# A change to a kernel

A Trainium2 kernel in raw Bass. Each change is traced through the code before it is run; then its result is given, and at the end why.

## The kernel

This version passes the check below. Parts that the changes do not touch are left out, as marked.

~~~python
from contextlib import ExitStack
import numpy as np
import concourse.bass as bass
from concourse import mybir
F32 = mybir.dt.float32
BF16 = mybir.dt.bfloat16
I32 = mybir.dt.int32
U32 = mybir.dt.uint32
U8 = mybir.dt.uint8
ACT = mybir.ActivationFunctionType
ALU = mybir.AluOpType
AX = mybir.AxisListType
P = 128
D = 256
C = D // P
H = 16
DH = D // H
HC = P // DH
TG = 4
GT = TG * P
# ... lines 21 to 23 left out
def ge(eng, sem, value):
    if isinstance(value, (int, np.integer)) and value <= 0:
        return
    eng.wait_ge(sem, value)
# ... lines 28 to 30 left out
    def __init__(self, nc, ctx, phase):
        self.nc, self.ctx, self.phase, self.sems = nc, ctx, phase, []
        ctx.callback(self.clear)
    def sb(self, name, shape, dt=F32):
        return self.ctx.enter_context(self.nc.sbuf_tensor(f"{self.phase}_{name}", shape, dt))
    def bank(self, name, dt=F32):
        width = 512 if dt == F32 else 1024
        return self.ctx.enter_context(self.nc.psum_tensor(f"{self.phase}_{name}", [P, width], dt))
    def sem(self, name):
        self.sems.append(self.ctx.enter_context(self.nc.semaphore(f"{self.phase}_{name}")))
        return self.sems[-1]
# ... lines 42 to 45 left out
            def _(pool):
                first = 0
                for i in range(1, len(numbers) + 1):
                    if i == len(numbers) or numbers[i] != numbers[i - 1] + 1:
                        pool.sem_clear(range(numbers[first], numbers[i - 1] + 1))
                        first = i
def bcast(ap, axis, count):
    ap = ap.unsqueeze(axis)
    shape = list(ap.shape)
    shape[axis] = count
# ... lines 56 to 58 left out
def rows(vector, partitions=P):
    return vector.partition_broadcast(partitions)
class Evacuations:
    def __init__(self, ops, before, job_base, bases):
        self.names, self.jobs = [x[:2] for x in ops], [x[2] for x in ops]
        self.names_before, self.before = [x[:2] for x in before], [x[2] for x in before]
        self.job_base, self.bases = job_base, bases
# ... lines 66 to 80 left out
def settle(eng, sh):
    eng.sem_inc(sh.settled, 1)
def build_constants(nc, sh, ctx):
    m = Memory(nc, ctx, "const")
    sh.ident = m.sb("ident", [P, P])
    sh.ident_bf = m.sb("ident_bf", [P, P], BF16)
    sh.power = m.sb("power", [P, TG])
    made, copied = m.sem("made"), m.sem("copied")
    loaded = m.sem("loaded")
    sh.settled = m.sem("settled")
    sh.pool_dma_sems = [ctx.enter_context(nc.semaphore(f"pool_dma{i}")) for i in range(POOL_DMA_SEMS)]
    with nc.Block() as block:
        @block.gpsimd
        def _(pool):
            nc.gpsimd.memset(sh.ident[:], 0.0).then_inc(made, 1)
            pool.wait_ge(made, 1)
            nc.gpsimd.memset(sh.power[:], -0.5)
            nc.gpsimd.affine_select(out=sh.ident[:], in_=sh.ident[:], compare_op=ALU.not_equal, fill=1.0,
                                    base=0, pattern=[[-1, P]], channel_multiplier=1).then_inc(made, 1)
        @block.vector
        def _(dve):
            dve.wait_ge(made, 2)
            nc.vector.tensor_copy(sh.ident_bf[:], sh.ident[:]).then_inc(copied, 1)
        @block.sync
        def _(sp):
            sp.dma_start(sh.X[:, :, :], sh.x_dram.rearrange("b t d -> t b d")).then_inc(loaded, 16)
            sp.wait_ge(loaded, 16)
# ... lines 108 to 121 left out
        stats = m.sb("stats", [P, TG, 6])
        moments = m.sb("moments", [P, TG, 2])
        veps = m.sb("veps", [P, TG])
        rstd = m.sb("rstd", [P, TG])
        ln = m.sb("ln", [P, 2, TG, D])
        lnT = m.sb("lnT", [P, C, GT])
# ... lines 128 to 147 left out
        tbank = [m.bank(f"t{i}") for i in range(2)]
        vbank = [m.bank(f"v{i}") for i in range(2)]
        jbank = [m.bank(f"j{i}") for i in range(2)]
        w_in = m.sem("w_in")
        zeroed = m.sem("zeroed")
        ctx_in, mask_dma, v_in = m.sem("ctx_in"), m.sem("mask_dma"), m.sem("v_in")
        bn_done, stats_done, veps_done, rstd_done = m.sem("bn"), m.sem("stats"), m.sem("veps"), m.sem("rstd")
        ln_done, best_done, mask_done = m.sem("ln"), m.sem("best"), m.sem("mask")
# ... lines 156 to 160 left out
        t_done, eT_done, av_done = m.sem("t"), m.sem("eT"), m.sem("av")
# ... lines 162 to 176 left out
        middle = []
# ... lines 178 to 185 left out
        prologue = [("STATS", 0, None, 0), ("LN", 0, None, 0)] + proj
        first = [x for x in middle if x[3] == 0]
        last = [x for x in middle if x[0] not in front]
# ... lines 189 to 219 left out
        block = ctx.enter_context(nc.Block())
# ... lines 221 to 285 left out
                        nc.gpsimd.tensor_scalar(veps[:, :], moments[:, :, 1], cfg["eps"], None, ALU.add)\
# ... lines 287 to 346 left out
                            lnop = nc.vector.tensor_scalar(ln[:, np_, b, :], cfg["src"][:, bass.ds(n * TG + b, 1), :]
                                                           .rearrange("p o d -> p (o d)"), moments[:, b, 0:1],
                                                           rstd[:, b:b + 1], ALU.subtract, ALU.mult)
# ... lines 350 to 547 left out
class Chain:
    def __init__(self, eng, sem, start, per):
        self.eng, self.sem, self.start, self.per = eng, sem, start, per
    def group(self, g):
        self.base, self.k = (0 if isinstance(g, int) and g < 0 else self.start + g * self.per), 0
    def link(self, ins):
        self.k += 1
        ins.then_inc(self.sem, 1)
        self.eng.wait_ge(self.sem, self.base + self.k)
def run_groups(eng, emit, G, prologue, middle, last):
    emit(-1, 1, prologue)
    emit(0, 0, middle)
    with eng.Fori(0, (G - 2) // 2) as t:
        emit(t * 2 + 1, 1, middle)
        emit(t * 2 + 2, 0, middle)
    emit(G - 1, 1, last)
def tile_of(stream, t):
    return stream[:, bass.ds(t, 1), :].rearrange("p o d -> p (o d)")
def ffn(nc, sh, name, G, cfg):
    with ExitStack() as ctx:
        m = Memory(nc, ctx, name)
        affine, post = cfg["affine"], cfg["post"]
        F = cfg["F"]
        NF = F // P
        resident = cfg.get("resident")
        w1 = resident[0] if resident else m.sb("w1", [P, C, F])
        w2 = resident[1] if resident else m.sb("w2", [P, NF, D])
        b1 = m.sb("b1", [P, NF])
        b2 = m.sb("b2", [P, D])
        vec = {}
        for k, src in (("g", affine and affine[0]), ("b", affine and affine[1]),
                       ("pg", post and post[0]), ("pb", post and post[1])):
            if src is not None:
                vec[k] = (m.sb(k, [P, D]), src)
        stats = m.sb("stats", [P, TG, 6])
        moments = m.sb("moments", [P, TG, 2])
        veps, rstd = m.sb("veps", [P, TG]), m.sb("rstd", [P, TG])
        pmoments = m.sb("pmoments", [P, TG, 2])
        pveps, prstd = m.sb("pveps", [P, TG]), m.sb("prstd", [P, TG])
        ln = m.sb("ln", [P, 2, TG, D])
        lnT = m.sb("lnT", [P, 2, C, GT])
        hT = m.sb("hT", [P, 4, GT])
        y = m.sb("y", [P, TG, D])
        hbank = [m.bank(f"h{i}") for i in range(2)]
        ybank = [m.bank(f"y{i}") for i in range(TG)]
        tbank = [m.bank(f"t{i}") for i in range(C)]
        w_in = m.sem("w_in")
        stats_done, veps_done, rstd_done, ln_done = m.sem("stats"), m.sem("veps"), m.sem("rstd"), m.sem("ln")
        pstats_done, pveps_done, prstd_done = m.sem("pstats"), m.sem("pveps"), m.sem("prstd")
        chain_sem = m.sem("chain")
        t_done, lnT_done = m.sem("t"), m.sem("lnT")
        h_done, act_done, y_done, out_done = m.sem("h"), m.sem("act"), m.sem("y"), m.sem("out")
# ... lines 600 to 609 left out
        prologue = [("STATS",), ("LN",), ("lnT", 0), ("lnT", 1)]
        middle, last = schedule(True), schedule(False)
        loads = (0 if resident else 2) + 2 + len(vec)
        block = ctx.enter_context(nc.Block())
        @block.sync
        def _(sp):
            if not resident:
                sp.dma_start(w1[:, :, :], cfg["w1"].rearrange("(c p) n -> p c n", p=P)).then_inc(w_in, 16)
                sp.dma_start(w2[:, :, :], cfg["w2"].rearrange("(c p) n -> p c n", p=P)).then_inc(w_in, 16)
            sp.dma_start(b1[:, :], column(cfg["b1"]), allow_slow_non_contiguous=True).then_inc(w_in, 16)
            sp.dma_start(b2[:, :], rows(cfg["b2"])).then_inc(w_in, 16)
            for dst, src in vec.values():
                sp.dma_start(dst[:, :], rows(src)).then_inc(w_in, 16)
# ... lines 623 to 630 left out
                        nc.gpsimd.tensor_scalar(veps[:, :], moments[:, :, 1], cfg["eps"], None, ALU.add)\
# ... lines 632 to 643 left out
        def _(dve):
# ... lines 645 to 648 left out
            def emit(g, par, ops):
# ... lines 650 to 652 left out
                for op in ops:
                    if op[0] == "STATS":
                        for b in range(TG):
                            bn = nc.vector.bn_stats(stats[:, b, :], tile_of(cfg["src"], n * TG + b))
# ... lines 657 to 664 left out
                            lnop = nc.vector.tensor_scalar(ln[:, np_, b, :], tile_of(cfg["src"], n * TG + b),
                                                           moments[:, b, 0:1], rstd[:, b:b + 1], ALU.subtract, ALU.mult)
# ... lines 667 to 672 left out
                    if op[0] == "OUT":
                        dve.wait_ge(y_done, (g + 1) * NF)
                        for b in range(TG):
                            add = nc.vector.tensor_tensor(y[:, b, :], ybank[b][:, 0:D], b2[:, :], ALU.add)
# ... lines 677 to 704 left out
            def emit(g, par, ops):
                n = g + 1
                for op in ops:
                    if op[0] == "lnT":
                        act.wait_ge(t_done, n * C + op[1] + 1)
                        nc.scalar.activation(lnT[:, 1 - par, op[1], :], tbank[op[1]][:, :], ACT.Identity).then_inc(lnT_done, 1)
                    if op[0] == "H":
                        U = g * NF + op[1]
                        act.wait_ge(h_done, U + 1)
                        ge(act, y_done, U - 3)
                        nc.scalar.activation(hT[:, op[1] % 4, :], hbank[op[1] % 2][:, :], cfg["act"],
                                             bias=b1[:, op[1]:op[1] + 1]).then_inc(act_done, 1)
# ... lines 717 to 751 left out
def attention_narrow(nc, sh, name, G, cfg):
    with ExitStack() as ctx:
# ... lines 754 to 757 left out
        SLOTS = KW // H
# ... lines 759 to 763 left out
        stats, moments = m.sb("stats", [P, TG, 6]), m.sb("moments", [P, TG, 2])
        veps, rstd = m.sb("veps", [P, TG]), m.sb("rstd", [P, TG])
        ln = m.sb("ln", [P, 2, TG, D])
        lnT = m.sb("lnT", [P, C, GT])
# ... lines 768 to 792 left out
        tbank = m.bank("t")
        xbank = m.bank("x")
        w_in, ctx_in, mask_in_done = m.sem("w_in"), m.sem("ctx_in"), m.sem("mask_in")
        heads_made, heads_step = m.sem("heads_made"), m.sem("heads_step")
        stats_done, veps_done, rstd_done, ln_done = m.sem("stats"), m.sem("veps"), m.sem("rstd"), m.sem("ln")
# ... lines 798 to 802 left out
        ot_done, oT_done, out_done, res_done = m.sem("ot"), m.sem("oT"), m.sem("out"), m.sem("res")
        chain_sem = m.sem("chain")
# ... lines 805 to 808 left out
        J = dict(((x[0], x[1]), x) for x in proj)
        prologue = [("STATS",), ("LN",)] + proj
        last = [("S",), ("SOFT",), ("PT",), ("AV",), ("NORM",), ("OT",), ("OUT",)]
        middle = [("S",), ("SOFT",), ("STATS",), ("LN",), J["lnT", 0], J["lnT", 1], J["q", 0], ("PT",), J["q", 1],
                  J["k", 0], ("AV",), J["k", 1], ("NORM",), J["v", 0], ("OT",), J["v", 1]] \
# ... lines 814 to 823 left out
        block = ctx.enter_context(nc.Block())
# ... lines 825 to 864 left out
            def emit(g, par, ops):
                n = g + 1
                for op in ops:
                    if op[0] == "STATS":
                        pool.wait_ge(stats_done, n + 1)
                        settle(pool, sh)
                        nc.gpsimd.tensor_scalar(veps[:, :], moments[:, :, 1], cfg["eps"], None, ALU.add)\
                          .then_inc(veps_done, 1)
                        pool.wait_ge(veps_done, n + 1)
                        nc.gpsimd.tensor_tensor(rstd[:, :], veps[:, :], sh.power[:, :], ALU.pow).then_inc(rstd_done, 1)
            run_groups(pool, emit, G, prologue, middle, last)
        @block.vector
        def _(dve):
# ... lines 878 to 881 left out
            def emit(g, par, ops):
# ... lines 883 to 887 left out
                for op in ops:
# ... lines 889 to 894 left out
                            bn = nc.vector.bn_stats(stats[:, b, :], tile_of(cfg["src"], n * TG + b))
# ... lines 896 to 914 left out
                            lnop = nc.vector.tensor_scalar(ln[:, np_, b, :], tile_of(cfg["src"], n * TG + b),
                                                           moments[:, b, 0:1], rstd[:, b:b + 1], ALU.subtract, ALU.mult)
# ... lines 917 to 1005 left out
                    if op[0] == "OUT":
                        dve.wait_ge(out_done, g + 1)
                        for i in range(2):
                            add = nc.vector.tensor_tensor(res[:, 2 * i:2 * i + 2, :],
# ... lines 1010 to 1144 left out
def quantised_weights(nc, name, weights, steps):
    QMAX, SCALING = steps
    ROUND = 1.5 * 2.0 ** 23
    with ExitStack() as ctx:
# ... lines 1149 to 1157 left out
        w_in, most_done, all_done, low_done = m.sem("w_in"), m.sem("most"), m.sem("all"), m.sem("low")
        chain_sem = m.sem("chain")
# ... lines 1160 to 1171 left out
        def _(sp):
            for i, (_, wT, A, BT) in enumerate(weights):
                sp.dma_start(w[i][:, :, :], wT.rearrange("(c p) n -> p c n", p=P)).then_inc(w_in, 16)
                sp.dma_start(a[i][:, :], A).then_inc(w_in, 16)
                sp.dma_start(b[i][:, :], BT).then_inc(w_in, 16)
        @block.gpsimd
        def _(pool):
            pool.wait_ge(most_done, 1)
            nc.gpsimd.partition_all_reduce(most_all[:, :], most[:, :], P, bass.bass_isa.ReduceOp.max).then_inc(all_done, 1)
        @block.tensor
        def _(pe):
            pe.wait_ge(w_in, 48 * N)
            for i, c, n0, width, bank, at in low_rank_pieces():
                mm = nc.tensor.matmul(banks[bank][:, at:at + width], a[i][:, c * P:(c + 1) * P], b[i][:, n0:n0 + width],
                                      start=True, stop=True)
            mm.then_inc(low_done, 1)
        @block.vector
        def _(dve):
            chain = Chain(dve, chain_sem, 0, 0)
# ... lines 1191 to 1209 left out
def ffn_quantised(nc, sh, name, G, cfg):
    F = cfg["F"]
    with ExitStack() as ctx:
        m = Memory(nc, ctx, name + "_w")
        w1, w2 = m.sb("w1", [P, C, F]), m.sb("w2", [P, F // P, D])
# ... lines 1215 to 1220 stand in the diff
        self.eng, self.sem, self.per, self.k = eng, sem, per, per
    def at(self, index):
        assert self.k == self.per, (self.k, self.per)
        self.base, self.k = index * self.per, 0
    def link(self, ins):
        self.k += 1
        ins.then_inc(self.sem, 1)
        self.eng.wait_ge(self.sem, self.base + self.k)
# ... lines 1229 to 1235 left out
        def _(dve):
            nc.vector.memset(zero[:, :], 0.0).then_inc(set_, 1)
        @block.sync
        def _(sp):
            sp.wait_ge(set_, 1)
            for table in (sh.token_rows, sh.sum_rows):
                sp.dma_start(table[sh.NT * P:, :].rearrange("(r p) d -> p r d", p=P), bcast(zero[:, :], 1, spare // P))\
                  .then_inc(done, 16)
            sp.wait_ge(done, 32)
def route(nc, sh, name, G, cfg):
    E, K, CAP = cfg["E"], cfg["K"], cfg["CAP"]
    table = cfg["table"]
    NS = table.shape[0]
    with ExitStack() as ctx:
        m = Memory(nc, ctx, name)
        wg = m.sb("wg", [P, C, E])
        bias = m.sb("bias", [P, E]) if cfg["bg"] is not None else None
        sbias = m.sb("sbias", [P, E]) if cfg["sb"] is not None else None
        b2 = m.sb("b2", [E, D]) if cfg["b2"] is not None else None
# ... lines 1255 to 1257 left out
        ones = m.sb("ones", [P, P], BF16)
        initial = m.sb("initial", [P, NS // P, 2], I32)
# ... lines 1260 to 1266 stand in the diff
        best = m.sb("best", [P, TG, 8])
        best_at = m.sb("best_at", [P, TG, 8], U32)
# ... lines 1269 to 1275 left out
        weight = m.sb("weight", [P, TG, K])
        slot_f, over = m.sb("slot_f", [P, TG, K]), m.sb("over", [P, TG, K])
        slot = m.sb("slot", [P, 2, TG * K], U32)
        pay = m.sb("pay", [P, 2, TG * K, 2], I32)
        kept = m.sb("kept", [P, TG, K])
# ... lines 1281 to 1289 stand in the diff
        rows_out = [m.sem(f"rows_out{i}") for i in range(2)]
        stats_done, veps_done, rstd_done, ln_done = m.sem("stats"), m.sem("veps"), m.sem("rstd"), m.sem("ln")
        t_done, lnT_done, l_done = m.sem("t"), m.sem("lnT"), m.sem("l")
        logit_done, exp_done, taken_done, p_done = m.sem("logit"), m.sem("exp"), m.sem("taken"), m.sem("p")
# ... lines 1294 to 1303 stand in the diff
        block = block_context.enter_context(nc.Block())
        @block.sync
        def _(sp):
            sp.dma_start(wg[:, :, :], cfg["wg"].rearrange("(c p) e -> p c e", p=P)).then_inc(w_in, 16)
            for dst, src in ((bias, cfg["bg"]), (sbias, cfg["sb"])):
                if dst is not None:
                    sp.dma_start(dst[:, :], rows(src)).then_inc(w_in, 16)
            if bias2:
# ... lines 1312 to 1317 stand in the diff
                n = g + 1
                for op in ops:
                    if op[0] == "T":
                        sp.wait_ge(ln_done, n + 1)
                        sp.dma_start(sh.token_rows[bass.ds(n * GT, GT), :].rearrange("(b t) d -> t b d", t=P),
# ... lines 1323 to 1328 stand in the diff
                                     cfg["src"][:, bass.ds(g * TG, TG), :]).then_inc(x_out, 16)
            run_groups(sp, emit, G, prologue, middle, last)
# ... lines 1331 to 1336 stand in the diff
                           allow_small_or_imprecise_dtypes=True)
            nc.gpsimd.iota(token_no[:, :], [[P, G * TG]], base=0, channel_multiplier=1)
# ... lines 1339 to 1347 left out
            def emit(g, par, ops):
                n = g + 1
                for op in ops:
                    if op[0] == "STATS":
                        pool.wait_ge(stats_done, n + 1)
                        settle(pool, sh)
                        nc.gpsimd.tensor_scalar(veps[:, :], moments[:, :, 1], cfg["eps"], None, ALU.add)\
                          .then_inc(veps_done, 1)
                        pool.wait_ge(veps_done, n + 1)
                        nc.gpsimd.tensor_tensor(rstd[:, :], veps[:, :], sh.power[:, :], ALU.pow).then_inc(rstd_done, 1)
                    if op[0] == "PLACE" and CAP is not None:
                        pool.wait_ge(slot_done, g + 1)
# ... lines 1360 to 1371 left out
        def _(dve):
# ... lines 1373 to 1379 left out
            def emit(g, par, ops):
                n = g + 1
                by_k = lambda t: t[:, :, :].rearrange("p (b k) e -> p b k e", b=TG)
                for op in ops:
                    if op[0] == "STATS":
                        front.at(n)
                        for b in range(TG):
                            bn = nc.vector.bn_stats(stats[:, b, :], tile_of(cfg["src"], n * TG + b))
                        front.link(bn)
                        settle(dve, sh)
                        for b in range(TG):
                            bn = nc.vector.bn_aggr(moments[:, b, :], stats[:, b, :])
                        bn.then_inc(stats_done, 1)
                    if op[0] == "LN":
                        dve.wait_ge(rstd_done, n + 1)
                        ge(dve, rows_out[1 - par], 8 * n if par == 1 else 8 * (n - 1))
                        for b in range(TG):
                            lnop = nc.vector.tensor_scalar(ln[:, 1 - par, b, :], tile_of(cfg["src"], n * TG + b),
# ... lines 1398 to 1442 left out
                    if op[0] == "PLACE":
# ... lines 1444 to 1447 left out
                        if CAP is None:
                            nc.vector.tensor_copy(all_at[:, bass.ds(g * TG, TG), :], at_f[:, :, :])
                            nc.vector.tensor_copy(all_place[:, bass.ds(g * TG, TG), :], place[:, :, :]).then_inc(slot_done, 1)
                        else:
# ... lines 1452 to 1459 left out
                            nc.vector.tensor_copy(pay4[:, :, :, 0], bcast(token_no[:, bass.ds(g * TG, TG)], 2, K))
                            w = best[:, :, 0:K] if cfg["weight"] == "best" else weight[:, :, :]
                            nc.vector.tensor_copy(pay4[:, :, :, 1].bitcast(F32), w).then_inc(slot_done, 1)
                        if bias2 and cfg["weight"] == "one":
                            nc.vector.tensor_copy(wsum[:, :, :], taken[:, par, :, :]).then_inc(wsum_done, 1)
                        if bias2 and cfg["weight"] == "best":
                            back.link(nc.vector.tensor_scalar(kept[:, :, :], place[:, :, :], float(CAP), None, ALU.is_lt))
# ... lines 1467 to 1472 stand in the diff
                            dst = cfg["src"][:, bass.ds(g * TG + 2 * i, 2), :]
                            add = nc.vector.tensor_tensor(dst, bbank[i][:, :].rearrange("p (b d) -> p b d", b=2), dst, ALU.add)
                        add.then_inc(x_done, 1)
            run_groups(dve, emit, G, prologue, middle, last)
        @block.scalar
        def _(act):
            def emit(g, par, ops):
                n = g + 1
                for op in ops:
# ... lines 1482 to 1488 stand in the diff
                    if op[0] == "BIAS2":
                        act.wait_ge(wt_done, g + 1)
                        nc.scalar.activation(wT[:, :, :].rearrange("e b t -> e (b t)"), wbank[0:E, :], ACT.Identity)\
                          .then_inc(wT_done, 1)
            run_groups(act, emit, G, prologue, middle, last)
        @block.tensor
        def _(pe):
            pe.wait_ge(w_in, 16 * loads)
            pe.wait_ge(const, 2)
            def emit(g, par, ops):
                n = g + 1
# ... lines 1500 to 1509 stand in the diff
                        pe.wait_ge(lnT_done, (n + 1) * C)
# ... lines 1511 to 1517 stand in the diff
                        pe.wait_ge(taken_done, g + 1)
                        pe.wait_ge(so_far_done, g + 1)
                        for b in range(TG):
                            out = pbank[:, b * E:(b + 1) * E]
                            nc.tensor.matmul(out, before[:, :], taken[:, par, b, :], start=True, stop=False)
                            for a in range(b):
# ... lines 1524 to 1529 stand in the diff
                        for b in range(TG):
                            mm = nc.tensor.transpose(wbank[0:E, b * P:(b + 1) * P], wsum[:, b, :], sh.ident[:, :])
# ... lines 1532 to 1543 left out
def place_in_tiles(nc, sh, m, cfg, all_at, all_place, so_far, ones, expert_no, token_no, table_set):
    E, K, table, tile_expert = cfg["E"], cfg["K"], cfg["table"], cfg["tile_expert"]
    TILES = table.shape[0] // P
# ... lines 1547 to 1560 left out
    with nc.Block() as block:
        @block.tensor
        def _(pe):
            nc.tensor.matmul(bank[:, 0:E], ones[:, :], so_far[:, 0, :], start=True, stop=True).then_inc(count_done, 1)
        @block.gpsimd
        def _(pool):
            nc.gpsimd.iota(tile_no[:, :], [[1, TILES]], base=0, channel_multiplier=0, allow_small_or_imprecise_dtypes=True)\
              .then_inc(no_done, 1)
            pool.wait_ge(slots_done, 1)
            pool.wait_ge(table_set, 16)
            for i in range(NK):
                nc.gpsimd.indirect_dma_start(table, bass.IndirectOffsetOnAxis(ap=slot[:, i:i + 1], axis=0), pay[:, i, :],
                                             None, bounds_check=table.shape[0] - 1, oob_is_err=False).then_inc(out, 16)
            pool.wait_ge(out, 16 * NK)
# ... lines 1575 to 1605 left out
def experts(nc, sh, name, cfg):
    T, S, U, F = cfg["TILES"], cfg["S"], cfg["unroll"], cfg["F"]
    gated = cfg.get("w3T") is not None
    FW = F // 2 if gated else P
    NF = F // FW
    WIDTH = 2 * F if gated else F
    SLOTS = 4
    with ExitStack() as ctx:
# ... lines 1614 to 1628 left out
        HB = -(-WIDTH // 512)
# ... lines 1630 to 1659 left out
            def load(i, u):
                if gated and exists(i):
                    ge(sp, y_done, i - SLOTS + 1)
                    for half, src in ((0, cfg["w1T"]), (1, cfg["w3T"])):
                        sp.dma_start(w1[:, u % SLOTS, :, half * F:(half + 1) * F],
                                     src[bass.ds(i, 1), :, :].rearrange("o (c p) n -> p (o c) n", p=P))\
                          .then_inc(w_in[u % SLOTS], 16)
                    sp.dma_start(w2[:, u % SLOTS, :, :],
                                 cfg["w2T"][bass.ds(i, 1), :, :].rearrange("o (c p) n -> p (o c) n", p=FW))\
                      .then_inc(w_in[u % SLOTS], 16)
# ... lines 1670 to 1761 left out
        def _(pe):
# ... lines 1763 to 1771 left out
            def step(s, u):
                par = u % 2
                if exists(s - 1):
                    pe.wait_ge(g_done, s)
                    ge(pe, hT_done, (s - 1) * (1 if gated else NF))
                    for f in range(NF):
                        at = (f % per_th) * S
                        tr = nc.tensor.transpose(thbank[f // per_th][0:FW, at:at + S], g[:, 1 - par, f * FW:(f + 1) * FW],
# ... lines 1780 to 1798 left out
                if exists(s - 1):
# ... lines 1800 to 1812 left out
                    mm.then_inc(y_done, 1)
            transpose_x(0, 0)
            run_tiles(step, pe)
class ResidentExperts:
    def __init__(self, m, E, F, w1_dram, w2_dram, b1_dram):
        self.E, self.F, self.w1_dram, self.w2_dram, self.b1_dram = E, F, w1_dram, w2_dram, b1_dram
        self.w1 = m.sb("w1", [P, C, E * F])
        self.w2 = m.sb("w2", [P, F // P, E * D])
        self.b1 = m.sb("b1", [P, E * (F // P)])
        self.sem = m.sem("w_in")
        self.loaded = (self.sem, 16 * (2 * E + 1))
# ... lines 1824 to 1826 left out
    def load(self, eng, e):
        F = self.F
        eng.dma_start(self.w1[:, :, bass.ds(e * F, F)],
                      self.w1_dram[bass.ds(e, 1), :, :].rearrange("o (c p) f -> p (o c) f", p=P)).then_inc(self.sem, 16)
        eng.dma_start(self.w2[:, :, bass.ds(e * D, D)],
                      self.w2_dram[bass.ds(e, 1), :, :].rearrange("o (f p) d -> p (o f) d", p=P)).then_inc(self.sem, 16)
def ffn_all_resident_routed(nc, sh, name, G, cfg):
    with ExitStack() as ctx:
        m = Memory(nc, ctx, name)
        T, S, F, E = cfg["TILES"], cfg["S"], cfg["F"], cfg["E"]
# ... lines 1837 to 1849 left out
                def _(pool):
                    nc.gpsimd.iota(tile_expert[:, :].rearrange("p (e h) -> p e h", h=HALVES), [[1, E], [0, HALVES]], base=0,
                                   channel_multiplier=0).then_inc(numbered, 1)
                    pool.wait_ge(numbered, 1)
# ... lines 1854 to 1856 left out
        experts(nc, sh, name + "_tiles", dict(TILES=T, S=S, table=views, unroll=cfg["unroll"],
                                              weighted=cfg["weight"] != "one", F=F, w1=weights.w1, w2=weights.w2, b1=weights.b1, w_in=weights.loaded,
                                              act=cfg["act"], expert=expert))
        reload = m.sem("reload")
        with nc.Block() as block:
            @block.sync
# ... lines 1863 to 2004 stand in the diff
    F = a["L0_xattn_ffn_w1"].shape[1]
    EPS, EPS_L0 = 1e-5, 1e-6
    E0, K0 = a["L0_ffn_Wg"].shape[1], 2
    T0 = B * K0 + E0
    E2, CAP2, S2 = a["L2_ffn_gate_w"].shape[1], 160, 80
    E3, K3, CAP3 = a["L3_ffn_gate_wT"].shape[1], 6, 128
# ... lines 2011 to 2013 left out
    with ExitStack() as ctx:
        sh = Shared()
        sh.NT = B
        sh.X = ctx.enter_context(nc.sbuf_tensor("X", [P, B, D], F32))
        sh.x_dram, sh.ctx_dram, sh.ctxT_dram = a["x"], a["ctx_1024"], a["ctxT"]
        sh.token_rows = nc.dram_tensor("token_rows", [B * P + spare, D], F32, kind="Internal").ap()
        sh.sum_rows = nc.dram_tensor("sum_rows", [B * P + spare, D], F32, kind="Internal").ap()
        table = lambda i, slots: nc.dram_tensor(f"table{i}", [slots, 2], I32, kind="Internal").ap()
        build_constants(nc, sh, ctx)
        zero_rows(nc, sh, ctx)
        with ExitStack() as inner:
            Y = inner.enter_context(nc.sbuf_tensor("Y", [P, B, D], F32))
# ... lines 2026 to 2038 left out
        ffn_all_resident_routed(nc, sh, "l0moe", G, dict(
            part("L0_ffn_", "Wg", "bg", "W1", "b1", "W2", "b2"),
            src=sh.X, eps=EPS, E=E0, K=K0, CAP=None, sb=None, weight="one", table=table(0, T0 * P), trash=([[0, T0]], 1),
            TILES=T0, S=P, F=F, act=ACT.Relu, unroll=2))
# ... lines 2043 to 2053 left out
        ffn_all_resident_routed(nc, sh, "l2moe", G, dict(
            part("L2_ffn_", "w1", "b1", "w2", "b2"), wg=a["L2_ffn_gate_w"], bg=a["L2_ffn_gate_b"],
            src=sh.X, eps=EPS, E=E2, K=1, CAP=CAP2, sb=None, weight="best", table=table(2, E2 * CAP2),
            trash=([[1, E2 * CAP2 // P]], E2 * CAP2 // P), TILES=E2 * CAP2 // S2, S=S2, F=F, act=ACT.Gelu_apprx_tanh,
            unroll=2))
        attention_heads(nc, sh, "l3att", G, dict(
            wq=None, wk=None, wv=None, wo=a["L3_xattn_W_outT"], bq=None, bk=None, bv=None, bo=a["L3_xattn_b_out"],
            src=sh.X, dst=sh.X, base="dst", eps=EPS, ctx=True, mask=None, scale=D ** -0.5))
# ... lines 2062 to 2071 stand in the diff
        out_stored = Memory(nc, ctx, "out").sem("stored")
        with nc.Block() as block:
            @block.sync
            def _(sp):
                sp.dma_start(out.rearrange("b t d -> (b t) d"), sh.sum_rows[0:B * P, :]).then_inc(out_stored, 16)
                sp.wait_ge(out_stored, 16)
# ... lines 2078 to 2109 left out
~~~

## The check

Each version is built for the chip and then run in the instruction-level simulator with its race detector on. The run must end, and the outputs must be finite and agree with the reference within bounds. A version can fail by a data race, a semaphore race, a deadlock, NaN or inf, wrong values, a read of memory that it has not written, or a refusal by the build. The simulator fills memory that was never written with NaN and refuses most reads of bytes that still belong to an earlier tile. The race detector takes semaphore waits and drains, with what follows from them, as order. Queue order serves between TensorE's matmuls and transposes, except in the row-tile case below; on another engine it does not order a compute instruction's write after an earlier compute instruction's read, whatever the distance. It also counts as data races, when nothing orders them, two engines on one PSUM bank and 32-partition quadrant, reads included; two matmuls from different row tiles of one tiling mode into one bank and quadrant; and two Pool instructions in which different Q7 cores both read or both write the same 16 partitions, the cores being counted from each operand's start partition. A wait on an engine's compute instruction covers its earlier compute instructions. Most reads of SBUF or PSUM bytes last written under another tensor's name are refused, padding included.

## Change 1, to the kernel above

~~~diff
--- before.py
+++ after.py
@@ -1215,6 +1215,67 @@
         quantised_weights(nc, name + "_quant", [(w1, cfg["w1T"], cfg["A1"], cfg["B1T"]), (w2, cfg["w2T"], cfg["A2"], cfg["B2T"])],
                           (127.0, 2.0))
         ffn(nc, sh, name, G, dict(cfg, resident=(w1, w2), affine=None, post=None))
+class SharedExpert:
+    NF = 4
+    def __init__(self, nc, sh, m, cfg, lnT, lnT_done):
+        self.nc, self.sh, self.cfg, self.lnT, self.lnT_done = nc, sh, cfg, lnT, lnT_done
+        self.FW = cfg["F"] // self.NF
+        self.w13 = [m.sb(x, [P, C, cfg["F"]]) for x in ("shared_w1", "shared_w3")]
+        self.w2 = m.sb("shared_w2", [self.FW, self.NF, D])
+        self.sil = m.sb("sil", [self.FW, 2, GT])
+        self.hT = m.sb("hT", [self.FW, self.NF, GT])
+        self.hbank = [[m.bank(f"h{i}_{j}") for j in range(2)] for i in range(2)]
+        self.ybank = [m.bank(f"y{i}") for i in range(2)]
+        self.loaded, self.stored = m.sem("shared_in"), m.sem("stored")
+        self.h_done, self.sil_done, self.gate_done = m.sem("h"), m.sem("sil"), m.sem("gate")
+        self.y_done, self.out_done = m.sem("y"), m.sem("out")
+    def load(self, sp):
+        for dst, src in zip(self.w13, (self.cfg["w1T"], self.cfg["w3T"])):
+            sp.dma_start(dst[:, :, :], src.rearrange("(c p) n -> p c n", p=P)).then_inc(self.loaded, 16)
+        sp.dma_start(self.w2[:, :, :], self.cfg["w2T"].rearrange("(c p) n -> p c n", p=self.FW)).then_inc(self.loaded, 16)
+    def store(self, sp, g):
+        sp.wait_ge(self.out_done, g + 1)
+        sp.dma_start(self.sh.sum_rows[bass.ds(g * GT, GT), :].rearrange("(b t) d -> t b d", t=P),
+                     self.cfg["dst"][:, bass.ds(g * TG, TG), :]).then_inc(self.stored, 16)
+    def hidden(self, pe, g, par, f):
+        U = g * self.NF + f
+        if isinstance(g, int) and g == 0 and f == 0:
+            pe.wait_ge(self.loaded, 48)
+        if f == 0:
+            pe.wait_ge(self.lnT_done, C * (g + 1))
+        ge(pe, self.gate_done, U - 1)
+        for j in range(2):
+            for c in range(C):
+                mm = self.nc.tensor.matmul(self.hbank[f % 2][j][0:self.FW, :],
+                                           self.w13[j][:, c, f * self.FW:(f + 1) * self.FW],
+                                           self.lnT[:, par, c, :], start=(c == 0), stop=(c == C - 1))
+        mm.then_inc(self.h_done, 1)
+    def activate(self, act, g, f):
+        U = g * self.NF + f
+        act.wait_ge(self.h_done, U + 1)
+        ge(act, self.gate_done, U - 1)
+        self.nc.scalar.activation(self.sil[:, f % 2, :], self.hbank[f % 2][0][0:self.FW, :], self.cfg["act"])\
+            .then_inc(self.sil_done, 1)
+    def gate(self, dve, g, f):
+        dve.wait_ge(self.sil_done, g * self.NF + f + 1)
+        ge(dve, self.y_done, g)
+        self.nc.vector.tensor_tensor(self.hT[:, f, :], self.sil[:, f % 2, :], self.hbank[f % 2][1][0:self.FW, :],
+                                     ALU.mult).then_inc(self.gate_done, 1)
+    def second(self, pe, g):
+        pe.wait_ge(self.gate_done, (g + 1) * self.NF)
+        ge(pe, self.out_done, g)
+        for b in range(TG):
+            for f in range(self.NF):
+                mm = self.nc.tensor.matmul(self.ybank[b // 2][:, (b % 2) * D:(b % 2 + 1) * D],
+                                           self.hT[:, f, b * P:(b + 1) * P], self.w2[:, f, :],
+                                           start=(f == 0), stop=(f == self.NF - 1))
+        mm.then_inc(self.y_done, 1)
+    def add(self, dve, g):
+        dve.wait_ge(self.y_done, g + 1)
+        for i in range(2):
+            dst = self.cfg["dst"][:, bass.ds(g * TG + 2 * i, 2), :]
+            add = self.nc.vector.tensor_tensor(dst, self.ybank[i][:, :].rearrange("p (b d) -> p b d", b=2), dst, ALU.add)
+        add.then_inc(self.out_done, 1)
 FAR = 1.0e6
 class Steps:
     def __init__(self, eng, sem, per):
@@ -1260,7 +1321,7 @@
         stats, moments = m.sb("stats", [P, TG, 6]), m.sb("moments", [P, TG, 2])
         veps, rstd = m.sb("veps", [P, TG]), m.sb("rstd", [P, TG])
         ln = m.sb("ln", [P, 2, TG, D])
-        lnT = m.sb("lnT", [P, C, GT])
+        lnT = m.sb("lnT", [P, 2, C, GT])
         logit, prob = m.sb("logit", [P, TG, E]), m.sb("prob", [P, TG, E])
         choice = m.sb("choice", [P, TG, E]) if sbias is not None else prob
         top, total, inv = m.sb("top", [P, TG]), m.sb("total", [P, TG]), m.sb("inv", [P, TG])
@@ -1281,9 +1342,13 @@
         wsum, wT = m.sb("wsum", [P, TG, E]), m.sb("wT", [E, TG, P])
         if CAP is None:
             all_at, all_place = m.sb("all_at", [P, G * TG, K]), m.sb("all_place", [P, G * TG, K])
-        tb = [m.bank(f"t{i}") for i in range(C)]
-        lbank, pbank, wbank = m.bank("l"), m.bank("p"), m.bank("w")
-        bbank = [m.bank(f"b{i}") for i in range(2)]
+        shared = cfg.get("shared")
+        tb = [m.bank(f"t{i}") for i in range(1 if shared else C)]
+        lpbank = m.bank("lp")
+        lbank, pbank = lpbank[:, 0:256], lpbank[:, 256:512]
+        if b2 is not None:
+            wbank = m.bank("w")
+            bbank = [m.bank(f"b{i}") for i in range(2)]
         w_in, const, const_step = m.sem("w_in"), m.sem("const"), m.sem("const_step")
         table_set = m.sem("table_set")
         pay_out = [sh.pool_dma_sems.pop() for _ in range(2)]
@@ -1294,10 +1359,17 @@
         slot_done, wsum_done, wt_done, wT_done = m.sem("slot"), m.sem("wsum"), m.sem("wt"), m.sem("wT")
         b_done, x_done, x_out = m.sem("b"), m.sem("x"), m.sem("x_out")
         front_sem, back_sem, so_far_done = m.sem("front"), m.sem("back"), m.sem("so_far")
+        if shared:
+            shared = SharedExpert(nc, sh, m, shared, lnT, lnT_done)
         prologue = [("STATS",), ("LN",), ("T",), ("LG",)]
         bias2 = b2 is not None
-        middle = [("SOFT",), ("PICK",), ("STATS",), ("PLACE",), ("LN",), ("T",), ("LG",)] + [("BIAS2",)] * bias2
-        last = [("SOFT",), ("PICK",), ("PLACE",)] + [("BIAS2",)] * bias2
+        if shared:
+            middle = [("SOFT",), ("PICK",), ("H", 0), ("H", 1), ("ADD", -1), ("STATS",), ("PLACE",), ("H", 2), ("LN",), ("H", 3),
+                      ("T",), ("LG",), ("Y",)]
+            last = [x for x in middle if x not in prologue] + [("ADD", 0)]
+        else:
+            middle = [("SOFT",), ("STATS",), ("PICK",), ("LN",), ("T",), ("PLACE",), ("LG",)] + [("BIAS2",)] * bias2
+            last = [("SOFT",), ("PICK",), ("PLACE",)] + [("BIAS2",)] * bias2
         loads = 1 + sum(x is not None for x in (bias, sbias, b2))
         trash0 = sh.NT * P
         block_context = ExitStack()
@@ -1312,6 +1384,8 @@
                 sp.dma_start(b2[:, :], cfg["b2"]).then_inc(w_in, 16)
             if cfg.get("weights"):
                 cfg["weights"].first(sp)
+            if shared:
+                shared.load(sp)
             sp.wait_ge(const, 2)
             sp.dma_start(table.rearrange("(p r) c -> p r c", p=P), initial[:, :, :]).then_inc(table_set, 16)
             def emit(g, par, ops):
@@ -1323,6 +1397,8 @@
                                      ln[:, 1 - par, :, :]).then_inc(rows_out[1 - par], 16)
                     if op[0] == "SOFT" and cfg.get("weights"):
                         cfg["weights"].load(sp, g)
+                    if op[0] == "ADD" and not (isinstance(g, int) and g + op[1] < 0):
+                        shared.store(sp, g + op[1])
                     if op[0] == "BIAS2":
                         sp.wait_ge(x_done, g + 1)
                         sp.dma_start(sh.sum_rows[bass.ds(g * GT, GT), :].rearrange("(b t) d -> t b d", t=P),
@@ -1331,6 +1407,8 @@
             for sem in rows_out:
                 sp.wait_ge(sem, 16 * (G // 2))
             ge(sp, x_out, 16 * G * bias2)
+            if shared:
+                sp.wait_ge(shared.stored, 16 * G)
         @block.gpsimd
         def _(pool):
             nc.gpsimd.iota(expert_no[:, :], [[1, E]], base=0, channel_multiplier=0,
@@ -1467,6 +1545,10 @@
                             back.link(nc.vector.tensor_tensor(kept[:, :, :], kept[:, :, :], best[:, :, 0:K], ALU.mult))
                             nc.vector.tensor_tensor(wsum[:, :, :], hot[:, :, :], bcast(kept[:, :, 0], 2, E), ALU.mult)\
                               .then_inc(wsum_done, 1)
+                    if op[0] == "H":
+                        shared.gate(dve, g, op[1])
+                    if op[0] == "ADD" and not (isinstance(g, int) and g + op[1] < 0):
+                        shared.add(dve, g + op[1])
                     if op[0] == "BIAS2":
                         dve.wait_ge(b_done, g + 1)
                         for i in range(2):
@@ -1482,7 +1564,10 @@
                     if op[0] == "T":
                         for c in range(C):
                             act.wait_ge(t_done, n * C + c + 1)
-                            nc.scalar.activation(lnT[:, c, :], tb[c][:, :], ACT.Identity).then_inc(lnT_done, 1)
+                            nc.scalar.activation(lnT[:, 1 - par, c, :], tb[c % len(tb)][:, :], ACT.Identity)\
+                              .then_inc(lnT_done, 1)
+                    if op[0] == "H":
+                        shared.activate(act, g, op[1])
                     if op[0] == "SOFT":
                         act.wait_ge(logit_done, g + 1)
                         nc.scalar.activation(prob[:, :, :], logit[:, :, :], ACT.Exp).then_inc(exp_done, 1)
@@ -1500,10 +1585,10 @@
                 for op in ops:
                     if op[0] == "T":
                         pe.wait_ge(ln_done, n + 1)
-                        ge(pe, lnT_done, n * C)
                         for c in range(C):
+                            ge(pe, lnT_done, n * C + (c if shared else 0))
                             for b in range(TG):
-                                mm = nc.tensor.transpose(tb[c][:, b * P:(b + 1) * P], ln[:, 1 - par, b, c * P:(c + 1) * P],
+                                mm = nc.tensor.transpose(tb[c % len(tb)][:, b * P:(b + 1) * P], ln[:, 1 - par, b, c * P:(c + 1) * P],
                                                          sh.ident[:, :])
                             mm.then_inc(t_done, 1)
                     if op[0] == "LG":
@@ -1511,7 +1596,7 @@
                         ge(pe, logit_done, n)
                         for b in range(TG):
                             for c in range(C):
-                                mm = nc.tensor.matmul(lbank[:, b * E:(b + 1) * E], lnT[:, c, b * P:(b + 1) * P], wg[:, c, :],
+                                mm = nc.tensor.matmul(lbank[:, b * E:(b + 1) * E], lnT[:, 1 - par, c, b * P:(b + 1) * P], wg[:, c, :],
                                                       start=(c == 0), stop=(c == C - 1))
                         mm.then_inc(l_done, 1)
                     if op[0] == "PLACE":
@@ -1524,6 +1609,10 @@
                                 nc.tensor.matmul(out, ones[:, :], taken[:, par, a, :], start=False, stop=False)
                             mm = nc.tensor.matmul(out, ones[:, :], so_far[:, par, :], start=False, stop=True)
                         mm.then_inc(p_done, 1)
+                    if op[0] == "H":
+                        shared.hidden(pe, g, par, op[1])
+                    if op[0] == "Y":
+                        shared.second(pe, g)
                     if op[0] == "BIAS2":
                         pe.wait_ge(wsum_done, g + 1)
                         ge(pe, wT_done, g)
@@ -1863,142 +1952,6 @@
             def _(sp):
                 sp.dma_start(sh.X[:, :, :], sh.sum_rows[0:sh.NT * P, :].rearrange("(b t) d -> t b d", t=P)).then_inc(reload, 16)
                 sp.wait_ge(reload, 16)
-def shared_expert(nc, sh, name, G, cfg):
-    with ExitStack() as ctx:
-        m = Memory(nc, ctx, name)
-        F = cfg["F"]
-        NF = 4
-        FW = F // NF
-        w13 = [m.sb(x, [P, C, F]) for x in ("w1", "w3")]
-        w2 = m.sb("w2", [FW, NF, D])
-        stats, moments = m.sb("stats", [P, TG, 6]), m.sb("moments", [P, TG, 2])
-        veps, rstd = m.sb("veps", [P, TG]), m.sb("rstd", [P, TG])
-        ln = m.sb("ln", [P, 2, TG, D])
-        lnT = m.sb("lnT", [P, 2, C, GT])
-        sil = m.sb("sil", [FW, 2, GT])
-        hT = m.sb("hT", [FW, 2, NF, GT])
-        hbank = [[m.bank(f"h{i}_{j}") for j in range(2)] for i in range(2)]
-        ybank = [m.bank(f"y{i}") for i in range(2)]
-        tbank = [m.bank(f"t{i}") for i in range(C)]
-        w_in, stored = m.sem("w_in"), m.sem("stored")
-        stats_done, veps_done, rstd_done, ln_done = m.sem("stats"), m.sem("veps"), m.sem("rstd"), m.sem("ln")
-        chain_sem = m.sem("chain")
-        t_done, lnT_done = m.sem("t"), m.sem("lnT")
-        h_done, sil_done, gate_done, y_done, out_done = m.sem("h"), m.sem("sil"), m.sem("gate"), m.sem("y"), m.sem("out")
-        H_ = [("H", f) for f in range(NF)]
-        prologue = [("STATS",), ("LN",), ("lnT", 0), ("lnT", 1)]
-        middle = H_[:1] + [("STATS",)] + H_[1:3] + [("LN",)] + H_[3:] + [("lnT", 0), ("lnT", 1), ("OUT",)]
-        last = H_ + [("OUT",)]
-        block = ctx.enter_context(nc.Block())
-        @block.sync
-        def _(sp):
-            for dst, src in zip(w13, (cfg["w1T"], cfg["w3T"])):
-                sp.dma_start(dst[:, :, :], src.rearrange("(c p) n -> p c n", p=P)).then_inc(w_in, 16)
-            sp.dma_start(w2[:, :, :], cfg["w2T"].rearrange("(c p) n -> p c n", p=FW)).then_inc(w_in, 16)
-            def emit(g, par, ops):
-                if ("OUT",) in ops:
-                    sp.wait_ge(out_done, g + 1)
-                    sp.dma_start(sh.sum_rows[bass.ds(g * GT, GT), :].rearrange("(b t) d -> t b d", t=P),
-                                 cfg["dst"][:, bass.ds(g * TG, TG), :]).then_inc(stored, 16)
-            run_groups(sp, emit, G, prologue, middle, last)
-            sp.wait_ge(stored, 16 * G)
-        @block.gpsimd
-        def _(pool):
-            def emit(g, par, ops):
-                n = g + 1
-                for op in ops:
-                    if op[0] == "STATS":
-                        pool.wait_ge(stats_done, n + 1)
-                        settle(pool, sh)
-                        nc.gpsimd.tensor_scalar(veps[:, :], moments[:, :, 1], cfg["eps"], None, ALU.add)\
-                          .then_inc(veps_done, 1)
-                        pool.wait_ge(veps_done, n + 1)
-                        nc.gpsimd.tensor_tensor(rstd[:, :], veps[:, :], sh.power[:, :], ALU.pow).then_inc(rstd_done, 1)
-            run_groups(pool, emit, G, prologue, middle, last)
-        @block.vector
-        def _(dve):
-            chain = Chain(dve, chain_sem, 1, 1)
-            def emit(g, par, ops):
-                n = g + 1
-                chain.group(g)
-                for op in ops:
-                    if op[0] == "STATS":
-                        for b in range(TG):
-                            bn = nc.vector.bn_stats(stats[:, b, :], tile_of(cfg["src"], n * TG + b))
-                        chain.link(bn)
-                        settle(dve, sh)
-                        for b in range(TG):
-                            bn = nc.vector.bn_aggr(moments[:, b, :], stats[:, b, :])
-                        bn.then_inc(stats_done, 1)
-                    if op[0] == "LN":
-                        dve.wait_ge(rstd_done, n + 1)
-                        for b in range(TG):
-                            lnop = nc.vector.tensor_scalar(ln[:, 1 - par, b, :], tile_of(cfg["src"], n * TG + b),
-                                                           moments[:, b, 0:1], rstd[:, b:b + 1], ALU.subtract, ALU.mult)
-                        lnop.then_inc(ln_done, 1)
-                    if op[0] == "H":
-                        f = op[1]
-                        dve.wait_ge(sil_done, g * NF + f + 1)
-                        ge(dve, y_done, g - 1)
-                        nc.vector.tensor_tensor(hT[:, par, f, :], sil[:, f % 2, :], hbank[f % 2][1][0:FW, :], ALU.mult)\
-                          .then_inc(gate_done, 1)
-                    if op[0] == "OUT":
-                        dve.wait_ge(y_done, g + 1)
-                        for i in range(2):
-                            dst = cfg["dst"][:, bass.ds(g * TG + 2 * i, 2), :]
-                            add = nc.vector.tensor_tensor(dst, ybank[i][:, :].rearrange("p (b d) -> p b d", b=2), dst, ALU.add)
-                        add.then_inc(out_done, 1)
-            run_groups(dve, emit, G, prologue, middle, last)
-        @block.scalar
-        def _(act):
-            def emit(g, par, ops):
-                n = g + 1
-                for op in ops:
-                    if op[0] == "lnT":
-                        act.wait_ge(t_done, n * C + op[1] + 1)
-                        nc.scalar.activation(lnT[:, 1 - par, op[1], :], tbank[op[1]][:, :], ACT.Identity).then_inc(lnT_done, 1)
-                    if op[0] == "H":
-                        U = g * NF + op[1]
-                        act.wait_ge(h_done, U + 1)
-                        ge(act, gate_done, U - 1)
-                        nc.scalar.activation(sil[:, op[1] % 2, :], hbank[op[1] % 2][0][0:FW, :], cfg["act"]).then_inc(sil_done, 1)
-            run_groups(act, emit, G, prologue, middle, last)
-        @block.tensor
-        def _(pe):
-            def emit(g, par, ops):
-                n = g + 1
-                for op in ops:
-                    if op[0] == "lnT":
-                        c = op[1]
-                        pe.wait_ge(ln_done, n + 1)
-                        ge(pe, lnT_done, n * C - C + c + 1 if not isinstance(n, int) or n > 0 else 0)
-                        for b in range(TG):
-                            tr = nc.tensor.transpose(tbank[c][:, b * P:(b + 1) * P], ln[:, 1 - par, b, c * P:(c + 1) * P],
-                                                     sh.ident[:, :])
-                        tr.then_inc(t_done, 1)
-                    if op[0] == "H":
-                        f = op[1]
-                        U = g * NF + f
-                        if isinstance(g, int) and g == 0 and f == 0:
-                            pe.wait_ge(w_in, 48)
-                        if f == 0:
-                            pe.wait_ge(lnT_done, C * (g + 1))
-                        ge(pe, gate_done, U - 1)
-                        for j in range(2):
-                            for c in range(C):
-                                mm = nc.tensor.matmul(hbank[f % 2][j][0:FW, :], w13[j][:, c, f * FW:(f + 1) * FW],
-                                                      lnT[:, par, c, :], start=(c == 0), stop=(c == C - 1))
-                        mm.then_inc(h_done, 1)
-                    if op[0] == "OUT":
-                        pe.wait_ge(gate_done, (g + 1) * NF)
-                        ge(pe, out_done, g)
-                        for b in range(TG):
-                            for f in range(NF):
-                                mm = nc.tensor.matmul(ybank[b // 2][:, (b % 2) * D:(b % 2 + 1) * D],
-                                                      hT[:, par, f, b * P:(b + 1) * P], w2[:, f, :],
-                                                      start=(f == 0), stop=(f == NF - 1))
-                        mm.then_inc(y_done, 1)
-            run_groups(pe, emit, G, prologue, middle, last)
 def blocks_kernel(nc, a, out):
     B = a["x"].shape[0]
     G = B // TG
@@ -2062,10 +2015,9 @@
         table3 = table(3, E3 * CAP3)
         route(nc, sh, "l3route", G, dict(
             src=sh.X, eps=EPS, E=E3, K=K3, CAP=CAP3, wg=a["L3_ffn_gate_wT"], bg=None, sb=a["L3_ffn_gate_b"],
-            weight="score", b2=None, table=table3, trash=([[0, E3 * CAP3 // P]], 1)))
-        shared_expert(nc, sh, "l3shared", G, dict(
-            src=sh.X, dst=sh.X, eps=EPS, F=a["L3_ffn_ws1T"].shape[1], w1T=a["L3_ffn_ws1T"], w3T=a["L3_ffn_ws3T"],
-            w2T=a["L3_ffn_ws2T"], act=ACT.Silu))
+            weight="score", b2=None, table=table3, trash=([[0, E3 * CAP3 // P]], 1),
+            shared=dict(dst=sh.X, F=a["L3_ffn_ws1T"].shape[1], w1T=a["L3_ffn_ws1T"], w3T=a["L3_ffn_ws3T"],
+                        w2T=a["L3_ffn_ws2T"], act=ACT.Silu)))
         experts(nc, sh, "l3moe", dict(
             TILES=E3, S=CAP3, table=[(table3.rearrange("(r e) c -> r e c", e=E3), slice(0, E3))], unroll=4, weighted=True,
             F=a["L3_ffn_w1T"].shape[2], w1T=a["L3_ffn_w1T"], w2T=a["L3_ffn_w2T"], w3T=a["L3_ffn_w3T"], act=ACT.Silu))
~~~

### Trace

1. The hunks, in order.
 - `SharedExpert`: new class. SBUF `shared_w1/w3/w2`, `sil`, `hT`; six banks `h0_0..h1_1`, `y0`, `y1`; semaphores `shared_in`, `stored`, `h`, `sil`, `gate`, `y`, `out`.
 - `lnT` in `route` becomes `[P, 2, C, GT]`.
 - PSUM: `tb` is 1 bank with the shared expert and 2 without. `lbank` and `pbank` become columns 0:256 and 256:512 of one bank `lp`. `wbank` and `bbank` exist only with `b2`.
 - The schedule: a shared `middle`/`last`, and a new order for the other routes.
 - Sync: `shared.load`, `shared.store` at `ADD`, a final wait on `stored`.
 - Vector: `gate` at `H`, `add` at `ADD`.
 - Scalar: `lnT[:, 1 - par, c, :]`, `tb[c % len(tb)]`, `activate`.
 - Tensor: the wait before a transpose moves inside the `c` loop; `LG` reads `lnT[:, 1 - par, ...]`; `hidden` at `H`, `second` at `Y`.
 - `shared_expert` is removed and its call folded into the `l3route` call.

2. Bank count. Shared route: `tb` 1, `lp` 1, `h` 4, `y` 2, total 8 of 8. A route with `b2`: 2 + 1 + 1 + 2 = 6, and in `l0moe` one more for `place_in_tiles`. Each printed matmul output stays inside one bank: `hbank` takes GT = 512 fp32 columns, and each half of `ybank` takes 256. The total fits.

3. Single `tb` bank in the shared route. For c = 1, is the c = 0 data still being read? `ge(pe, lnT_done, n * C + (c if shared else 0))`: for n = 1, c = 1 this waits for 3, meaning ACT has copied group 1's c = 0. For n = 1, c = 0 it waits for 2, which is all of group 0. ACT waits `t_done >= n * C + c + 1`. The alternation closes.

4. `lnT` parity. At g = 0, par = 0, `T` writes slot 1 for group 1 while `hidden(0)` reads slot 0. At g = 1, par = 1, ACT writes slot 0, whose last readers on PE are `LG` of emit(-1) and `hidden(0)`. ACT waits on `t_done` from transposes issued later on PE, and a wait on an engine's compute instruction covers its earlier compute instructions. In the non-shared routes the same slot's reader is the earlier `LG`. This closes.

5. Hidden-layer ring. U = 2 on PE: `ge(pe, self.gate_done, U - 1)` waits for 1, so the gate of U = 0 has read `hbank[0][1]`, and that gate waited on `sil_done` 1, so ACT has read `hbank[0][0]`. ACT's `sil` slot uses the same count. `hT` is single: `gate` waits `y_done >= g`, so `second(g - 1)` has finished. `second(g)` waits `gate_done` at (g + 1) * 4 and `out_done >= g`, meaning `add(g - 1)` has read `ybank`; DVE runs `("ADD", -1)` during g, before its H 2. No cycle: H 0's gate at g needs `y_done` g, which PE issued at the end of g - 1. `last` adds `("ADD", 0)`, so `stored` reaches 16 * G: `ADD -1` is skipped at g = 0, and the final trip performs two. Closed.

6. `load` and the first reads: `hidden` at g = 0, f = 0 waits `loaded` 48, three loads of 16. `add` writes tiles of group g - 1 in X, while `LN` reads group g + 1, which is disjoint. `store` waits `out_done`. These close.

7. `lp` in the shared route. Does PE ever write one half while DVE uses the other half? By the skill page on PSUM, a different address in the same bank and quadrant still collides. DVE order is SOFT, PICK, ..., PLACE, H 2, LN. PE's PLACE matmuls wait `taken_done >= g + 1`, a count produced by picking from the group's scores, after the logits for that group were taken. PE's `LG` waits `lnT_done (n + 1) * C`, hence ACT, hence `t_done`, hence PE's `ln_done n + 1`, hence DVE's `LN`, which follows DVE's `PLACE`. A DVE read of `pbank` in `PLACE` is therefore finished before `LG` writes `lbank`. This half closes.

8. `lp` in the non-shared routes. The new order is `[("SOFT",), ("STATS",), ("PICK",), ("LN",), ("T",), ("PLACE",), ("LG",)]`, so `LN` now precedes `PLACE`. Does the chain of step 7 still hold? Trace g = 0, n = 1:
 - DVE: SOFT, STATS, PICK (`taken_done` 1), LN (`ln_done` 2), PLACE.
 - PE: T waits `ln_done` 2 and transposes; PLACE waits `taken_done` 1 and `so_far_done` 1, writes `pbank` and raises `p_done` to 1; LG waits `lnT_done` 4 and `logit_done` 1, then writes `lbank[:, b * E:(b + 1) * E]`.
 - ACT: reaches `lnT_done` 4 after the two transposes, which come before PE's PLACE.

9. Who reads `pbank`, and when? The DVE lines inside `PLACE` are left out in part. ACT's code is printed in full for T, SOFT, H and BIAS2 and does not touch `pbank`; GpSimd cannot access PSUM. The reader of the counts is therefore DVE. These counts are written by PE only after `T`, which waited for DVE's `LN`, so any DVE read of them falls after `LN`: in `PLACE`, where `place` is consumed, or later.

10. Does anything hold `LG` back until that read? `lnT_done` 4 depends on ACT and on transposes older than PE's PLACE. `logit_done` 1 comes from the handling of group 0's logits, before `PICK`. Neither is downstream of DVE's PLACE read, and `LG`'s two waits are both printed. PE can pass from PLACE straight to LG with no wait left unsatisfied, while DVE, released by `p_done`, reads columns 256:512. All of this is one bank and all 128 partitions. Separate columns do not help.

11. Is the non-shared branch used? `l0moe` and `l2moe` pass no `shared`, have `b2`, and run ahead of `l3route`. The call to `route` inside `ffn_all_resident_routed` is in omitted lines, but its cfg carries `table`, `CAP`, `trash` and `weight`, which `route` takes. Before the change, `lbank` and `pbank` were separate banks and PLACE preceded LN; the change undoes both.

12. Remaining places. The reordering produces no cycle: PE's PLACE needs DVE's PICK, which precedes DVE's LN, and of DVE's work PE's T needs only LN. `wbank` is named only under `BIAS2`, which requires `b2`. PLACE's accumulation groups finish before `LG` issues `start=True` in the same bank, so no open sum is cleared. The width of `lbank` needs 4E <= 256; E is not printed, so nothing is claimed there.

13. Weighing. The shared path is ordered throughout, including its shared `lp` bank. The two earlier routes have an unordered PE write of `lbank` and DVE read of `pbank` in one bank and every quadrant, from the first `middle` trip. No semaphore orders them on any schedule, and this is reached before `l3route`. The forecast is a data race through a PSUM bank conflict.

Verdict before the run: it fails with a data race (chance of passing: 5 in 100).

### Result

The version failed with a data race.

~~~text
PsumBankConflict: PSUM bank conflict (core 0): PE WRITE(l0moe_route_lp) and the earlier DVE READ(l0moe_route_lp) both use PSUM bank 2, partitions 0-31, and nothing orders them: the earlier instruction is DVE instruction #1263 and engine PE is only synchronized with DVE instructions through #1262.
Prior Instruction I-5533 : DVE TensorTensor wait:S[l0moe_route_p]>=1 out=[dt.float32@l0moe_route_work_set:[[64, 128], [1, 64]]] in=[dt.float32@l0moe_route_hot_set:[[64, 128], [1, 64]], dt.float32@l0moe_route_lp_set+256:[[512, 128], [8, 4], [0, 2], [1, 8]]] op=AluOpType.mult  update:S[l0moe_route_back]++1
Current Instruction I-5993 :  PE Matmult wait:S[l0moe_route_logit]>=1 out=[dt.float32@l0moe_route_lp_set:[[512, 128], [1, 8]]] in=[dt.float32@l0moe_route_wg_set:[[16, 128], [1, 8]], dt.float32@l0moe_route_lnT_set+1024:[[2048, 128], [1, 128]]] start_tensor_calc=True stop_tensor_calc=False tile_size=(128, 128) tile_position=(0, 0) 
~~~

## Trying a fix

Step 10 found it: PE #I-5993, released by `logit` >= 1, writes `l0moe_route_lp` while DVE I-5533 reads `lp` from 256; PE knows DVE only through #1262, not #1263. Separate banks for routes without `shared` supply the cure and keep their new order; `l2moe` shares it.

~~~diff
--- before.py
+++ after.py
@@ -1345,6 +1345,9 @@
         shared = cfg.get("shared")
         tb = [m.bank(f"t{i}") for i in range(1 if shared else C)]
-        lpbank = m.bank("lp")
-        lbank, pbank = lpbank[:, 0:256], lpbank[:, 256:512]
+        if shared:
+            lpbank = m.bank("lp")
+            lbank, pbank = lpbank[:, 0:256], lpbank[:, 256:512]
+        else:
+            lbank, pbank = m.bank("l"), m.bank("p")
         if b2 is not None:
             wbank = m.bank("w")
~~~

Without `shared`, `LG` and the reader of the counts now use different banks, so the pair cannot conflict. The next PLACE write waits for `taken_done`, which follows the previous read on DVE. The route then holds 2 + 2 + 1 + 2 = 7 banks, as before the change, and in `l0moe` one more for `place_in_tiles`. With `shared` the total stays 8 and `LN` after `PLACE` orders `lp`. What remains is a second fault in the left-out DVE lines or in the shared path, which the run had not reached. Chance of passing: 87 in 100.

The patched version passed the check.

The run confirms separate count and logit banks as enough for both routes without `shared`, and shows no second fault behind the first; the patched version was not run on a chip. That `taken_done` follows the previous count read on DVE rests on left-out lines, and the pass agrees with it. The patch cures the fault and adds no wait. It gives up the merged `lp` bank in those routes, which again hold one bank more, and keeps their new order. `l2moe` takes the same branch, so no other printed place needs mending.

## Why change 1 failed

The rule that decides the case comes from the Trainium skill's PSUM page: two engines may not use one bank and 32-partition quadrant at once, even at different columns.

Two things protected these lines before the change. `lbank` and `pbank` were separate banks, and PLACE ran before LN, so `ln_done` covered the count read before LG could start.

If the accesses overlapped on a chip, the hardware would not arbitrate: by the same page it raises `PSUM_COLLISION`, and colliding readers mostly get wrong data.

The trace in hindsight. Steps 8 to 10 decided it, and the message confirms the pair they name. Steps 9 and 10 partly rested on left-out DVE lines: that the reader is DVE's PLACE, and that the logit signal precedes PICK. The message settles that the reader is on DVE and waits for the counts. For the logit signal it shows only that waiting on it does not order the PE write after that read. Step 11 inferred the call to `route`, which the route's name in the message confirms. Step 12 left E open; the matmul output is 8 columns wide, so for `l0moe` 4 * 8 = 32 columns fit in 256. Step 13 named `l2moe` too, but the failing run stopped earlier; the patched version gives it separate banks as well. Step 13's reading of the shared path as ordered, `lp` included, agrees with the patched version's pass, which leaves that path unchanged.

To carry over. When two PSUM tensors share a bank, check on every route that uses it that waits, with what follows from them, order any two engines' accesses to one 32-partition quadrant of it, whatever the columns; a reordered schedule can take that order away.
